# A change to a kernel

A Trainium2 kernel in raw Bass. Each change is traced through the code before it is run; then its result is given, and at the end why.

## The inputs

From the reference program:

~~~python
kernel_name = 'mk_flamingo_gated_d2_seqx_r8_c8ef26'
~~~

The reference program's inputs, by name, type and shape:

~~~text
x: float32 [64, 64, 128]
ctx_2048: float32 [64, 64, 256]
mask_BxS2_if0: int32 [64, 64]
g_xattn: float32 [2]
g_ffn: float32 [2]
L0_xattn_w_qkv: float32 [384, 128]
L0_xattn_w_proj: float32 [128, 128]
L0_xattn_b_proj: float32 [128]
L0_ffn_gate_w: float32 [128, 8]
L0_ffn_sh_gate: float32 [128, 256]
L0_ffn_sh_up: float32 [128, 256]
L0_ffn_sh_down: float32 [256, 128]
L0_ffn_rt_gate: float32 [8, 128, 256]
L0_ffn_rt_up: float32 [8, 128, 256]
L0_ffn_rt_down: float32 [8, 256, 128]
L1_xattn_W_in: float32 [128, 128]
L1_xattn_b_in: float32 [128]
L1_xattn_g_res: float32 [128]
L1_xattn_g_init: float32 [256]
L1_ffn_router_w: float32 [8, 128]
L1_ffn_router_b: float32 [8]
L1_ffn_expert_w: float32 [8, 128, 128]
L1_ffn_expert_b: float32 [8, 128]
~~~

## The kernel

This version passes the check below. Parts that the changes do not touch are left out, as marked.

~~~python
from contextlib import ExitStack
import numpy as np
import concourse.bass as bass
from concourse import mybir
F32 = mybir.dt.float32
F16 = mybir.dt.float16
BF16 = mybir.dt.bfloat16
I32 = mybir.dt.int32
U32 = mybir.dt.uint32
ALU = mybir.AluOpType
ACT = mybir.ActivationFunctionType
AX = mybir.AxisListType
ds = bass.ds
P = 128
CREDIT = 2
TURN = 4
EPS = 1e-5
class Tile:
    def __init__(self, n, turn=None, unroll=TURN):
        self.n, self.turn = n, turn
        self.t = n if turn is None else n + unroll * turn
        self.pair = n // 2 if turn is None else n // 2 + unroll // 2 * turn
        self.quad = n // 4 if turn is None else n // 4 + turn
        self.par, self.slot = n % 2, n % 4
    def cols(self, width):
        return ds(self.t * width, width)
    def done(self, per_tile=1, event=0):
        return (self.t + CREDIT) * per_tile + event + 1
    def freed(self, per_tile=1, event=0, back=None):
        back = CREDIT * per_tile if back is None else back
        return (self.t + CREDIT) * per_tile + event + 1 - back
def walk(eng, tiles, depth, step, before_loop=None, unroll=TURN):
    first = -(-depth // unroll) * unroll
    assert tiles % unroll == 0 and tiles > first
    def peeled(s):
        step(lambda lag: Tile(s - lag) if 0 <= s - lag < tiles else None)
# ... lines 37 to 40 left out
    with eng.Fori(0, (tiles - first) // unroll) as turn:
        for k in range(unroll):
            step(lambda lag: Tile(first + k - lag, turn, unroll))
    for s in range(tiles, tiles + depth):
        peeled(s)
def flamingo_gated_two_layers(nc, x, ctx_k, ctx_v_swapped, consts, gates, w_qkv, w_proj, b_proj, gate_w,
                              sh_gate_up, sh_down, rt_gate_up, rt_down, patch_mask, w_in, b_in, g_res, g_init,
                              router_w, router_b, expert_w, expert_b, out):
    NT = x.shape[1] // P
    D = P
    H, HD = 16, 8
    HG, G = 4, 4
    SEQ = 64
    E = 8
    FF = 256
    PAIRS = P // SEQ
    NS = (NT * P + E * (P - 1)) // P
    NS += -NS % TURN
    CT = 4
    NC = NT // CT
    LAGS = 6
    with ExitStack() as ctx:
        def sb(name, shape, dt=F32):
            return ctx.enter_context(nc.sbuf_tensor(name, shape, dt))
        def sem(name):
            return ctx.enter_context(nc.semaphore(name))
        X = sb("X", [P, NT * D])
        CK = sb("CK", [P, NT * D])
        CV = sb("CV", [P, NT * D])
        VALL = sb("VALL", [P, NT * D])
        CW = [P, P, P, P, E, E, NS, 1, SEQ]
        CO = [sum(CW[:i]) for i in range(len(CW))]
        cst = sb("cst", [P, sum(CW)])
        identf, upper, ones, decay, exp_no, exp_no8, tile_start, patch_no, place_no = (
# ... lines 75 to 96 left out
        qbd = arena[:, 0:4 * G * HG * P // 2].bitcast(F16).rearrange("p (s g h t) -> p s g h t", s=4, g=G, h=HG)
# ... lines 98 to 105 left out
        XN2 = VALL
        XNT = sb("XNT", [P, NT * P])
        gatew = sb("gatew", [P, 64])
        LG = onT.rearrange("p s d -> p (s d)").rearrange("p (t e) -> p t e", e=E)
        top = sb("top", [P, NT])
        score = sb("score", [P, NT])
# ... lines 112 to 118 left out
        onesf = sb("onesf", [P, E * NT])
        cnt = sb("cnt", [P, 6, E])
        cnti = sb("cnti", [P, 2, E], I32)
        posf = sb("posf", [P, NT])
        posu = sb("posu", [P, NT], U32)
# ... lines 124 to 126 left out
        shgu = sb("shgu", [P, 2 * FF])
# ... lines 128 to 132 left out
        zeros = sb("zeros", [P, 8 * D])
# ... lines 134 to 137 left out
        ssk = sb("ssk", [P, NT])
        ssv = sb("ssv", [P, 2, NT])
        sqj = sb("sqj", [P, 2, D], BF16)
        crms = sb("crms", [P, NT])
        pm_i = sb("pm_i", [SEQ, SEQ], I32)
        pm = sb("pm", [SEQ, 6, SEQ])
        pcmp = kt[0:SEQ].rearrange("p s b g t -> p (s b g t)").bitcast(BF16).rearrange("p (a b) -> p a b", a=SEQ)
# ... lines 145 to 174 left out
        plugs = nc.dram_tensor("plugs", (NT * PAIRS, SEQ), F32).ap()
# ... lines 176 to 179 left out
        def twice_over(src):
            return src.unsqueeze(2).to_broadcast([P, H, 2, HD])
# ... lines 182 to 184 left out
        x_in = [sem(f"x_in{c}") for c in range(3)]
        ck_in = [sem(f"ck_in{c}") for c in range(3)]
        cv_in = [sem(f"cv_in{c}") for c in range(3)]
        consts_in = sem("consts_in")
        weights_in = sem("weights_in")
        weights_ready = sem("weights_ready")
        pool_consts = sem("pool_consts")
        gates_ready = sem("gates_ready")
        names = ("stats moments normed var_eps rstd_ready bias_added hi_ready v_kept lo_ready "
                 "ctx_hi v_half ctx_stacked xnT_done qkv_done xnT_kept qk_turned ctx_turned q_kept q_spread "
                 "k_kept ctx_kept scored maxed max_turned max_kept scored_t exped v_spread averaged "
                 "o_kept o_turned recip_ready o_normed on_turned on_kept projected x_updated")
        S = {n: sem("a_" + n) for n in names.split()}
        shift_placed = [sem("a_shift_placed0"), sem("a_shift_placed1")]
# ... lines 199 to 209 stand in the diff
        texp_ready = sem("texp_ready")
        scaled = sem("scaled")
        scattered = sem("scattered")
        for n in "gated lifted acted down added squared".split():
            S["h_" + n] = sem("h_" + n)
        xs_in = [sem(f"xs_in{c}") for c in range(4)]
        for n in "turned turned_kept lifted gated acted act_turned act_kept down kept".split():
            S["e_" + n] = sem("e_" + n)
        stored = sem("stored")
        y_in = [sem(f"y_in{c}") for c in range(NT // 4)]
        swapped = sem("swapped")
        swap_in = sem("swap_in")
        crms_step = sem("crms_step")
        plug_step = sem("plug_step")
        plug_out = sem("plug_out")
        plug_in = sem("plug_in")
        places_cleared = sem("places_cleared")
        rms_step = sem("rms_step")
        rms_ready = sem("rms_ready")
# ... lines 229 to 237 left out
        PLUG_STEPS = 8
        block = ctx.enter_context(nc.Block())
        def arrived(eng, sems, tile):
            if tile is not None and tile.turn is None:
                for c, (lo, _) in enumerate(TILE_CHUNKS):
                    if tile.n == lo:
                        eng.wait_ge(sems[c], 16)
                        eng.nop(nofuse=True)
        def credit(eng, *entries):
            for name, per_tile in entries:
                eng.sem_inc(S[name], CREDIT * per_tile)
        @block.sync
        def _(sp):
            sp.dma_start(X[:, 0:2 * D], x[:, 0:2 * D]).then_inc(x_in[0], 16)
            sp.dma_start(cst[:], consts).then_inc(consts_in, 16)
# ... lines 253 to 258 stand in the diff
                lo, hi = TILE_CHUNKS[c]
                if c:
# ... lines 261 to 273 stand in the diff
            def step(stage):
                a = stage(3)
                if a:
                    sp.wait_ge(S["max_kept"], a.done())
                    for hg in range(HG):
                        sp.dma_start(qbd[32 * hg + 24:32 * hg + 25, a.slot, :, hg, :],
                                     mT[HG * hg:HG * hg + G, a.par, :]).then_inc(shift_placed[a.par], 16)
            walk(sp, NT, LAGS, step)
            credit(sp, ("l_y_in", 1))
            sp.wait_ge(scattered, 16 * NT)
            def load_and_store(stage):
                l, d = stage(0), stage(7)
                if l:
                    if not (l.turn is None and l.n < 4):
                        sp.wait_ge(S["e_turned"], l.freed(back=4))
                    sp.dma_start(xs[:, l.slot, :], sorted_x[ds(l.t * P, P)]).then_inc(xs_in[l.slot], 16)
                if d:
                    sp.wait_ge(S["e_kept"], d.done())
                    sp.dma_start(sorted_y[ds(d.t * P, P)], YS[:, d.cols(D)]).then_inc(stored, 16)
            walk(sp, NS, 7, load_and_store)
            for c in range(NT // 4):
                sp.wait_ge(y_in[c], 64)
                sp.sem_inc(S["l_y_in"], 4)
            def store_out(stage):
                o = stage(9)
                if o:
                    sp.wait_ge(S["l_out_ready"], o.done())
                    sp.dma_start(out[:, o.cols(D)], X[:, o.cols(D)]).then_inc(out_done, 16)
            walk(sp, NT, 9, store_out)
            sp.wait_ge(out_done, 16 * NT)
        @block.gpsimd
# ... lines 305 to 318 stand in the diff
                if m:
                    pool.wait_ge(S["r_moments"], m.done())
                    pool.tensor_tensor(ve2[:, m.par:m.par + 1], mv2[:, m.par, 1:2], epsc[:], ALU.add)\
                        .then_inc(S["r_var_eps"], 1)
                    pool.tensor_copy(mvr[:, ds(m.t, 1)], mv2[:, m.par, 0:1])
                    pool.wait_ge(S["r_var_eps"], m.done())
                    pool.tensor_tensor(rstdr[:, ds(m.t, 1)], ve2[:, m.par:m.par + 1], halfneg[:], ALU.pow)\
                        .then_inc(S["r_copied"], 1)
                if a:
                    arrived(pool, cv_in, a)
                    pool.wait_ge(S["v_kept"], a.done())
                    pool.wait_ge(S["averaged"], a.freed(4, 3))
                    if f:
                        pool.wait_ge(S["bias_added"], f.freed(back=1))
                    for half in range(2):
                        if half:
                            pool.wait_ge(S["v_half"], a.done())
                        rows = slice(64 * half, 64 * half + 64)
                        pool.tensor_copy(vp[rows, a.par, half, :, 0:HD],
                                         VALL[rows, a.cols(D)].rearrange("p (h d) -> p h d", h=H))
                        pool.tensor_copy(vp[rows, a.par, 1 - half, :, 0:HD],
                                         CV[rows, a.cols(D)].rearrange("p (h d) -> p h d", h=H))\
                            .then_inc(S["v_spread" if half else "v_half"], 1)
                    pool.wait_ge(S["v_spread"], a.done())
                if l:
                    pool.wait_ge(S["moments"], l.done())
                    pool.tensor_tensor(ve[:, l.par:l.par + 1], mv[:, l.par, 1:2], epsc[:], ALU.add)\
                        .then_inc(S["var_eps"], 1)
                    pool.wait_ge(S["var_eps"], l.done())
                    pool.tensor_tensor(rstd[:, l.par:l.par + 1], ve[:, l.par:l.par + 1], halfneg[:], ALU.pow)\
                        .then_inc(S["rstd_ready"], 1)
                if f:
                    pool.wait_ge(S["normed"], f.done())
                    if f.turn is None and f.n == 0:
                        pool.wait_ge(weights_ready, 3)
                    xt = X[:, f.cols(D)]
                    pool.tensor_tensor(xt, xt, bproj[:], ALU.add).then_inc(S["bias_added"], 1)
            def loads():
                pool.wait_ge(cv_in[2], 16)
            walk(pool, NT, LAGS + 1, step, loads)
            pool.wait_ge(late_in, 16 * 11)
            pool.wait_ge(gates_ready, 1)
            for w, k in ((shd, 2), (rdn, 2), (binB, 1), (ginit, 1), (w1, 3)):
                pool.tensor_scalar(w[:], w[:], tgate[:, k:k + 1], None, ALU.mult).then_inc(late_ready, 1)
            pool.tensor_scalar(winT[:], winT[:], gres[:], tgate[:, 1:2], ALU.mult, ALU.mult).then_inc(late_ready, 1)
            pool.wait_ge(zeroed, 16 * (NS // 8))
            for t in range(NT):
                if t % 8 == 0:
                    pool.wait_ge(scaled, t // 8 + 1)
                pool.indirect_dma_start(out=sorted_x, out_offset=bass.IndirectOffsetOnAxis(ap=posu[:, t:t + 1], axis=0),
                                        in_=XN2[:, t * D:t * D + D], in_offset=None).then_inc(scattered, 16)
            pool.wait_ge(S["h_lifted"], Tile(NC - 1).done(2, 1))
            pool.memset(XNT[:], -1.0).then_inc(places_cleared, 1)
            pool.wait_ge(places_cleared, 1)
            pool.wait_ge(plug_step, PLUG_STEPS)
            pool.dma_start(plugs, pm[:, 5, :]).then_inc(plug_out, 16)
            pool.wait_ge(plug_out, 16)
            for q in range(PAIRS):
                rows = slice(SEQ * q, SEQ * q + SEQ)
                pool.dma_start(XNT[rows].rearrange("p (t s) -> p t s", t=NT)[:, :, SEQ * q:SEQ * q + SEQ],
                               plugs.rearrange("(t q) s -> q t s", q=PAIRS)[q:q + 1].to_broadcast([SEQ, NT, SEQ]))\
                    .then_inc(plug_in, 16)
            pool.wait_ge(S["h_squared"], Tile(NC - 1).done(2 * CT, 2 * CT - 1))
# ... lines 382 to 387 stand in the diff
            for t in range(NT):
                pool.indirect_dma_start(out=XN2[:, t * D:t * D + D], out_offset=None, in_=sorted_y,
                                        in_offset=bass.IndirectOffsetOnAxis(ap=posu[:, t:t + 1], axis=0))\
                    .then_inc(y_in[t // 4], 16)
            for h in range(2):
                half = slice(h * NT // 2, (h + 1) * NT // 2)
                pool.wait_ge(rms_ready, h + 1)
                pool.tensor_tensor(rr[:, half], rchain[:, 1, half], halfneg[:].to_broadcast([P, NT // 2]), ALU.pow)\
                    .then_inc(rms_step, 1)
            credit(pool, ("l_var_eps", 1), ("l_rstd", 1), ("l_added", 1))
            def last_step(stage):
                f, a = stage(1), stage(3)
                if f:
                    pool.wait_ge(S["l_hn_ready"], f.done())
                    if f.turn is None and f.n == 0:
                        pool.wait_ge(S["c_put"], Tile(NT - 1).done())
                    pool.tensor_tensor(X[:, f.cols(D)], X[:, f.cols(D)], DP[:, f.cols(D)], ALU.add)\
                        .then_inc(S["l_added"], 1)
                if a:
                    pool.wait_ge(S["l_moments2"], a.done())
                    pool.tensor_tensor(ve[:, a.par:a.par + 1], mv2[:, a.par, 1:2], epsc[:], ALU.add)\
# ... lines 409 to 414 left out
        def _(act):
            credit(act, ("xnT_kept", 1), ("exped", 4), ("on_kept", 1), ("hi_ready", 1), ("v_kept", 1),
                   ("max_kept", 1), ("o_kept", 1), ("ctx_hi", 1), ("q_kept", 1))
            act.wait_ge(consts_in, 32)
# ... lines 419 to 428 left out
            def step(stage):
# ... lines 430 to 438 left out
                if f:
# ... lines 440 to 442 left out
                    if f.turn is None and f.n == 0:
                        act.wait_ge(pool_consts, 2)
# ... lines 445 to 447 left out
                if f:
                    act.wait_ge(S["qk_turned"], f.freed())
                    act.wait_ge(S["qkv_done"], f.done())
                    for w in range(2):
                        src = PS[:, 4, P * (1 + w):P * (2 + w)].rearrange("p (h d) -> p h d", h=H)
                        last = nc.scalar.copy(hi_twice(f.par, w), twice_over(src))
                    last.then_inc(S["hi_ready"], 1)
# ... lines 455 to 461 left out
                if a:
                    if not (a.turn is None and a.n < 2):
# ... lines 464 to 471 left out
            credit(act, ("r_kept", 1), ("r_xnT_kept", 1), ("h_gated", 2), ("h_squared", 2 * CT),
                   ("e_turned_kept", 1), ("e_gated", 1),
                   ("e_act_kept", 1), ("c_dp_kept", 1), ("l_copied", 1), ("l_hn_ready", 1), ("l_hnT_kept", 1), ("l_xnT_kept", 1),
                   ("l_mask_kept", 1))
            def router_step(stage):
                f = stage(1)
                if f:
                    act.wait_ge(S["r_normed"], f.done())
                    nc.scalar.copy(XN2[:, f.cols(D)], xn[:, f.par, :]).then_inc(S["r_kept"], 1)
                    act.wait_ge(S["r_routed"], f.freed())
                    act.wait_ge(S["r_xnT_done"], f.done())
                    nc.scalar.copy(xnT[:, f.par, :], PS[:, f.par, 0:P])
                    nc.scalar.copy(XNT[:, f.cols(P)], PS[:, f.par, 0:P]).then_inc(S["r_xnT_kept"], 1)
# ... lines 485 to 490 stand in the diff
                    for i in range(2):
                        act.wait_ge(S["h_lifted"], c.done(2, i))
                        act.wait_ge(S["h_acted"], c.freed(2, i, back=2))
                        nc.scalar.activation(sg[:, i, :], PS[:, 2 * i, :], ACT.Silu).then_inc(S["h_gated"], 1)
                    for q in range(CT):
                        for half, ss in ((CK, ssk[:, ds(c.t * CT + q, 1)]), (CV, ssv[:, 0, ds(c.t * CT + q, 1)])):
                            k = int(half is CV)
                            act.wait_ge(S["h_squared"], c.freed(2 * CT, 2 * q + k, back=2))
                            nc.scalar.activation(sqj[:, k, :], half[:, ds((c.t * CT + q) * D, D)], ACT.Square,
                                                 accum_out=ss).then_inc(S["h_squared"], 1)
            walk(act, NC, 1, shared_step, unroll=2)
            def sorted_step(stage):
                f, s, a = stage(2), stage(3), stage(4)
# ... lines 504 to 517 left out
            def context_step(stage):
# ... lines 519 to 523 left out
                if s:
                    act.wait_ge(S["l_moments"], s.done())
                    nc.scalar.copy(mvl[:, ds(s.t, 1), :], mv[:, s.par, :].unsqueeze(1)).then_inc(S["l_copied"], 1)
            walk(act, NT, 3, context_step)
            act.wait_ge(mean_ready, 1)
            def last_step(stage):
                l, f, b, m = stage(0), stage(1), stage(5), stage(7)
                if l:
                    act.wait_ge(S["l_hnT_done"], l.freed())
                    nc.scalar.activation(hn[:, l.par, :], X[:, l.cols(D)], ACT.Identity, bias=mrr[:, ds(l.t, 1)],
                                         scale=rr[:, ds(l.t, 1)]).then_inc(S["l_hn_ready"], 1)
                if f:
                    act.wait_ge(S["l_mixed"], f.freed())
                    act.wait_ge(S["l_hnT_done"], f.done())
                    nc.scalar.copy(hnT[:, f.par, :], PS[:, 0, 0:P]).then_inc(S["l_hnT_kept"], 1)
                if b:
                    if not (b.turn is None and b.n < 2):
                        act.wait_ge(S["l_masked"], b.freed(back=4))
                    act.wait_ge(S["l_xnT_done"], b.done())
                    nc.scalar.copy(xnT4[:, b.slot, :], PS[:, 2, 0:P]).then_inc(S["l_xnT_kept"], 1)
                if m:
                    act.wait_ge(S["l_summed"], m.freed())
                    act.wait_ge(S["l_mask_turned"], m.done())
                    nc.scalar.copy(mask1T[:, m.par, :], bank16(0)[0:E, 512:512 + P]).then_inc(S["l_mask_kept"], 1)
            walk(act, NT, 9, last_step)
        @block.vector
        def _(dve):
# ... lines 551 to 556 stand in the diff
            dve.tensor_scalar(wqkv[:, 0:D], wqkv[:, 0:D], float(HD) ** -0.5, None, ALU.mult)
            dve.wait_ge(gates_ready, 1)
# ... lines 559 to 564 stand in the diff
                                  AX.X, ALU.max, negate=True).then_inc(S["maxed"], 1)
            def step(stage):
                l, f, s, a, n, m = (stage(i) for i in (0, 1, 2, 3, 6, 7))
                if m:
                    dve.wait_ge(S["x_updated"], m.done())
                    dve.nop(nofuse=True)
                    dve.bn_stats(str_[:, m.par, :], X[:, m.cols(D)]).then_inc(S["r_stats"], 1)
                if a:
                    max_chunk(a, 0)
                    max_chunk(a, 1)
                if m:
                    dve.wait_ge(S["r_copied"], m.freed())
                    dve.wait_ge(S["r_stats"], m.done())
                    dve.nop(nofuse=True)
                    dve.bn_aggr(mv2[:, m.par, :], str_[:, m.par, :])\
                        .then_inc(S["r_moments"], 1)
                if l:
                    arrived(dve, x_in, l)
                    dve.bn_stats(st[:, l.par, :], X[:, l.cols(D)]).then_inc(S["stats"], 1)
# ... lines 584 to 586 left out
                if s:
                    dve.wait_ge(S["q_kept"], s.done())
                    for b in range(2):
                        src = bank16(5)[:, 512:1024].rearrange("p (g t) -> p g t", g=G)[:, :, 64 * b:64 * b + 64]
                        last = dve.tensor_copy(kt[:, s.slot, b, :, 64 * b:64 * b + 64], src)
                    last.then_inc(S["k_kept"], 1)
                if s:
                    dve.wait_ge(S["ctx_turned"], s.done())
                    for b in range(2):
                        src = bank16(6)[:, 0:512].rearrange("p (g t) -> p g t", g=G)[:, :, 64 * b:64 * b + 64]
                        last = dve.tensor_copy(kt[:, s.slot, b, :, 64 * (1 - b):128 - 64 * b], src)
                    last.then_inc(S["ctx_kept"], 1)
                if s:
                    for hg in range(HG):
                        rows = slice(32 * hg, 32 * hg + 32)
                        last = dve.tensor_copy(qbd[rows, s.slot, :, hg, :], qc[rows])
                    last.then_inc(S["q_spread"], 1)
                if a:
                    max_chunk(a, 2)
                if n:
# ... lines 607 to 610 left out
                    dve.tensor_tensor(on[:, n.par, :].rearrange("p (h d) -> p h d", h=H), o[:, :, 0:HD],
                                      rden[:, n.par, :].unsqueeze(2).to_broadcast([P, H, HD]), ALU.mult)\
# ... lines 613 to 624 left out
                if l:
                    dve.wait_ge(S["xnT_done"], l.freed())
                    dve.wait_ge(S["rstd_ready"], l.done())
                    dve.tensor_scalar(xn[:, l.par, :], X[:, l.cols(D)], mv[:, l.par, 0:1],
                                      rstd[:, l.par:l.par + 1], ALU.subtract, ALU.mult).then_inc(S["normed"], 1)
                if n:
                    dve.wait_ge(S["bias_added"], n.done())
                    dve.wait_ge(S["projected"], n.done())
                    dve.tensor_tensor(X[:, n.cols(D)], PS[:, 6, P:2 * P], X[:, n.cols(D)], ALU.add)\
# ... lines 634 to 639 left out
            def router_step(stage):
                l, a = stage(0), stage(3)
                if l:
                    if l.turn is None and l.n == 0:
                        dve.wait_ge(S["r_copied"], Tile(NT - 1).done())
                    dve.wait_ge(S["r_xnT_done"], l.freed())
                    dve.wait_ge(S["r_kept"], l.freed())
                    dve.tensor_scalar(xn[:, l.par, :], X[:, l.cols(D)], mvr[:, ds(l.t, 1)],
                                      rstdr[:, ds(l.t, 1)], ALU.subtract, ALU.mult).then_inc(S["r_normed"], 1)
                if a:
                    dve.wait_ge(S["r_routed"], a.done())
                    dve.tensor_copy(LG[:, ds(a.t, 1), :], PS[:, 2 + a.par, 0:E].unsqueeze(1))\
                        .then_inc(S["r_logits"], 1)
            walk(dve, NT, 3, router_step)
            chained = [0]
            def then(ins):
                chained[0] += 1
                ins.then_inc(sort_step, 1)
                dve.wait_ge(sort_step, chained[0])
            def over_tiles(a):
                return a.unsqueeze(2).to_broadcast([P, E, NT])
            dve.wait_ge(S["r_logits"], Tile(NT - 1).done())
            then(dve.tensor_reduce(top[:], LG[:], AX.X, ALU.max))
            then(dve.tensor_tensor(isel[:], LG[:], top[:].unsqueeze(2).to_broadcast([P, NT, E]), ALU.is_equal))
            no8 = exp_no8.unsqueeze(1).to_broadcast([P, NT, E])
            then(dve.tensor_tensor(isel[:], isel[:], no8, ALU.mult))
# ... lines 666 to 672 stand in the diff
            then(dve.tensor_copy(tot[:], PS[:, 5, 0:E * NT].rearrange("p (e t) -> p e t", e=E)))
            then(dve.tensor_tensor_scan(run[:].rearrange("p e t -> p (e t)"), onesf[:],
                                        tot[:].rearrange("p e t -> p (e t)"), 0.0, ALU.mult, ALU.add))
            then(dve.tensor_reduce(cnt[:, 0, :], tot[:], AX.X, ALU.add))
            then(dve.tensor_scalar(cnti[:, 0, :], cnt[:, 0, :], float(P - 1), None, ALU.add))
            then(dve.tensor_scalar(cnti[:, 1, :], cnti[:, 0, :], 7, 7, ALU.logical_shift_right, ALU.logical_shift_left))
            then(dve.tensor_copy(cnt[:, 1, :], cnti[:, 1, :]))
            then(dve.tensor_tensor_scan(cnt[:, 2, :], onesf[:, 0:E], cnt[:, 1, :], 0.0, ALU.mult, ALU.add))
            then(dve.tensor_tensor(cnt[:, 3, :], cnt[:, 2, :], cnt[:, 1, :], ALU.subtract))
            then(dve.tensor_tensor(cnt[:, 4, :], cnt[:, 0, :], run[:, :, NT - 1], ALU.subtract))
            then(dve.tensor_tensor(cnt[:, 5, :], cnt[:, 3, :], cnt[:, 4, :], ALU.add))
            then(dve.tensor_tensor(run[:], run[:], tot[:], ALU.subtract))
            then(dve.tensor_tensor(run[:], PS[:, 4, 0:E * NT].rearrange("p (e t) -> p e t", e=E), run[:], ALU.add))
            then(dve.tensor_tensor(run[:], run[:], over_tiles(cnt[:, 5, :]), ALU.add))
# ... lines 687 to 697 stand in the diff
            digits = texpf[:].rearrange("p (s k) -> p s k", k=4)
            for k in range(1, 4):
                then(dve.scalar_tensor_tensor(out=digits[:, :, 0], in0=digits[:, :, k], scalar=float(E ** k),
                                              in1=digits[:, :, 0], op0=ALU.mult, op1=ALU.add))
            dve.tensor_copy(texp[:], digits[:, :, 0]).then_inc(texp_ready, 1)
            def shared_step(stage):
                c, d = stage(0), stage(1)
                if c:
                    for i in range(2):
                        if i == 0:
                            dve.wait_ge(S["h_down"], c.freed())
                        dve.wait_ge(S["h_gated"], c.done(2, i))
                        dve.tensor_tensor(hact[:, c.par, i, :], PS[:, 2 * i + 1, :], sg[:, i, :], ALU.mult)\
                            .then_inc(S["h_acted"], 1)
                if d:
                    dve.wait_ge(S["h_down"], d.done())
# ... lines 714 to 741 stand in the diff
                s, d = stage(3), stage(6)
                if d:
                    dve.wait_ge(S["e_down"], d.done())
                    dve.tensor_copy(YS[:, d.cols(D)], PS[:, 6 + d.par, 0:D]).then_inc(S["e_kept"], 1)
                if s:
                    dve.wait_ge(S["e_act_turned"], s.freed())
                    dve.wait_ge(S["e_gated"], s.done())
                    dve.tensor_tensor(hact[:, s.par, 0, 0:FF], PS[:, 2 + s.par, FF:2 * FF], sg[:, s.par, 0:FF],
                                      ALU.mult).then_inc(S["e_acted"], 1)
            walk(dve, NS, 7, sorted_step)
            dve.wait_ge(crms_step, 3)
            dve.wait_ge(plug_in, 32)
            dve.wait_ge(late_ready, 6)
            def context_step(stage):
                l, f, s, a = (stage(i) for i in range(4))
                if l:
                    dve.wait_ge(S["c_depooled"], l.freed())
                    dve.scalar_tensor_tensor(out=hp[:, l.par, :], in0=CK[:, l.cols(D)], scalar=crms[:, ds(l.t, 1)],
                                             in1=ginit[:], op0=ALU.mult, op1=ALU.mult).then_inc(S["c_hp_ready"], 1)
                if f:
                    dve.wait_ge(S["c_placed"], f.freed())
                    dve.tensor_scalar(pick[:, f.par, :], XNT[:, f.cols(P)], patch_no, None, ALU.is_equal)\
                        .then_inc(S["c_picked"], 1)
                if l:
                    dve.wait_ge(S["l_y_in"], l.done())
                    dve.tensor_tensor(X[:, l.cols(D)], X[:, l.cols(D)], XN2[:, l.cols(D)], ALU.add)\
# ... lines 768 to 774 left out
                if f:
                    dve.wait_ge(S["l_x2"], f.done())
                    dve.nop(nofuse=True)
                    dve.bn_stats(st[:, f.par, :], X[:, f.cols(D)]).then_inc(S["l_stats"], 1)
                if a:
                    dve.wait_ge(S["c_placed"], a.done())
                    dve.tensor_tensor(DP[:, a.cols(D)], PS[:, 2 + a.par, 0:D], binB[:], ALU.add)\
                        .then_inc(S["c_put"], 1)
            walk(dve, NT, 3, context_step)
            dve.wait_ge(S["l_copied"], Tile(NT - 1).done())
            var = mvl[:, :, 1]
            dve.tensor_scalar(rchain[:, 0, :], var, EPS, EPS, ALU.add, ALU.mult).then_inc(rms_eps, 1)
            dve.wait_ge(rms_eps, 1)
            for h in range(2):
                half = slice(h * NT // 2, (h + 1) * NT // 2)
                dve.tensor_tensor(rchain[:, 1, half], rchain[:, 0, half], mvl[:, half, 1], ALU.add)\
                    .then_inc(rms_ready, 1)
            dve.wait_ge(rms_step, 2)
            dve.scalar_tensor_tensor(out=mrr[:], in0=mvl[:, :, 0], scalar=-1.0, in1=rr[:], op0=ALU.mult,
                                     op1=ALU.mult).then_inc(mean_ready, 1)
            def last_step(stage):
                a, b, r, m, o = (stage(i) for i in (3, 4, 6, 7, 9))
                if a:
                    dve.wait_ge(S["l_added"], a.done())
                    dve.wait_ge(S["l_mixed"], a.done())
                    dve.tensor_tensor(X[:, a.cols(D)], PS[:, 1, 0:D], X[:, a.cols(D)], ALU.add).then_inc(S["l_x3"], 1)
                if b:
                    dve.wait_ge(S["l_xnT_done"], b.freed())
                    dve.wait_ge(S["l_rstd"], b.done())
                    dve.tensor_scalar(xn[:, b.par, :], X[:, b.cols(D)], mv2[:, b.par, 0:1], rstd[:, b.par:b.par + 1],
                                      ALU.subtract, ALU.mult).then_inc(S["l_normed"], 1)
                if r:
                    dve.wait_ge(S["l_routed"], r.done())
                    dve.tensor_tensor(lg1[:, r.par, :], PS[:, 3, 0:E], rb1[:], ALU.add).then_inc(S["l_lg"], 1)
                if a:
                    dve.wait_ge(S["l_x3"], a.done())
                    dve.nop(nofuse=True)
                    dve.bn_stats(st[:, a.par, :], X[:, a.cols(D)]).then_inc(S["l_stats2"], 1)
# ... lines 813 to 824 left out
                if m:
                    dve.wait_ge(S["l_spread"], m.done())
                    dve.wait_ge(S["l_summed"], m.freed())
                    dve.tensor_tensor(z[:, m.par], PS[:, 4:6, :].rearrange("p b (e t) -> p (b e) t", t=P),
                                      xnT4[:, m.slot, :].unsqueeze(1).to_broadcast([P, E, P]), ALU.mult)\
# ... lines 830 to 833 left out
                if o:
                    dve.wait_ge(S["l_summed"], o.done())
                    dve.tensor_tensor(X[:, o.cols(D)], PS[:, 6 + o.par, 0:D], X[:, o.cols(D)], ALU.add)\
                        .then_inc(S["l_out_ready"], 1)
                if r:
# ... lines 839 to 841 left out
                    dve.tensor_scalar(mask1[:, r.par, 0, :], exp_no, ixf[:, r.par, 0:1], None, ALU.is_equal)\
                        .then_inc(S["l_mk0"], 1)
                    dve.wait_ge(S["l_mk0"], r.done())
                    dve.scalar_tensor_tensor(out=mask1[:, r.par, 1, :], in0=exp_no, scalar=ixf[:, r.par, 1:2],
                                             in1=mask1[:, r.par, 0, :], op0=ALU.is_equal, op1=ALU.add)\
# ... lines 847 to 849 left out
        def _(pe):
# ... lines 851 to 854 left out
            pe.wait_ge(pool_consts, 2)
            def scores_for_max(a, j):
# ... lines 857 to 861 left out
                for hg in range(HG):
                    for b in range(2):
                        last = nc.tensor.matmul(PS[64 * b:64 * b + 64, j % 2, hg * P:hg * P + P],
                                                qbd[:, a.slot, j, hg, 64 * b:64 * b + 64], kt[:, a.slot, b, j, :],
                                                start=True, stop=True)
                last.then_inc(S["scored"], 1)
            def scores_by_key(b, j):
# ... lines 869 to 872 left out
                for g2 in range(2):
                    g = 2 * (j % 2) + g2
                    last = nc.tensor.matmul(PS[:, 2 + j % 2, 256 * g2:256 * g2 + 256], kt[:, b.slot, seq, g, :],
                                            qbd[:, b.slot, g, :, SEQ * seq:SEQ * seq + SEQ], start=True, stop=True)
                last.then_inc(S["scored_t"], 1)
            def average(b, j):
# ... lines 879 to 883 left out
                for g2 in range(2):
                    g = 2 * (j % 2) + g2
                    for hg in range(HG):
                        last = nc.tensor.matmul(PS[32 * hg:32 * hg + 32, 7, g * P + SEQ * seq:g * P + SEQ * seq + SEQ],
                                                vp[:, b.par, seq, g * HG + hg, :],
                                                pexp[:, j, (g2 * HG + hg) * SEQ:(g2 * HG + hg + 1) * SEQ],
                                                start=True, stop=True)
                last.then_inc(S["averaged"], 1)
            def turn_stack(s, w, bank, col, done):
                for g in range(G):
                    last = nc.tensor.transpose(
                        bank16(bank)[:, col + g * P:col + (g + 1) * P],
                        stack[:, s.par, w, g * HG:g * HG + HG, :].rearrange("p h c -> p (h c)"), ident16[:])
                if done:
                    last.then_inc(S[done], 1)
            def step(stage):
# ... lines 900 to 941 left out
                if n:
# ... lines 943 to 945 left out
                    for g in range(G):
                        last = nc.tensor.transpose(PS[:, 5, g * P:g * P + P], oS[:, n.par, g * P:g * P + P], identf)
                    last.then_inc(S["o_turned"], 1)
# ... lines 949 to 954 left out
                    nc.tensor.transpose(PS[:, 6, 0:P], on[:, n.par, :], identf).then_inc(S["on_turned"], 1)
                if b:
                    average(b, 3)
                if a:
                    pe.wait_ge(S["maxed"], a.done(4, 3))
                    nc.tensor.transpose(bank16(0)[0:H, 0:P], negm[:, a.par, :, :].rearrange("p h g -> p (h g)"),
                                        ident16[:]).then_inc(S["max_turned"], 1)
                if n:
                    pe.wait_ge(S["on_kept"], n.done())
                    nc.tensor.matmul(PS[:, 6, P:2 * P], onT[:, n.par, :], wproj[:], start=True, stop=True)\
                        .then_inc(S["projected"], 1)
            walk(pe, NT, LAGS, step)
            credit(pe, *((n, 1) for n in ("r_xnT_done r_routed h_down e_turned e_act_turned e_lifted e_down c_depooled "
# ... lines 968 to 974 stand in the diff
                    pe.wait_ge(S["r_xnT_kept"], f.freed())
                    pe.wait_ge(S["r_normed"], f.done())
                    nc.tensor.transpose(PS[:, f.par, 0:P], xn[:, f.par, :], identf).then_inc(S["r_xnT_done"], 1)
                if s:
                    pe.wait_ge(S["r_logits"], s.freed())
                    pe.wait_ge(S["r_xnT_kept"], s.done())
                    nc.tensor.matmul(PS[:, 2 + s.par, 0:64], xnT[:, s.par, :], gatew[:], start=True, stop=True)\
                        .then_inc(S["r_routed"], 1)
            walk(pe, NT, 3, router_step)
            pe.wait_ge(sort_step, 5)
            oh = onehot[:].rearrange("p e t -> p (e t)")
            nc.tensor.matmul(PS[:, 4, 0:E * NT], upper16[:], oh, start=True, stop=True)
            nc.tensor.matmul(PS[:, 5, 0:E * NT], ones16[:], oh, start=True, stop=True).then_inc(ranked, 1)
            def shared_step(stage):
                c, d = stage(0), stage(1)
                if c:
                    if c.turn is None and c.n == 0:
                        pe.wait_ge(S["r_xnT_kept"], Tile(NT - 1).done())
                        pe.wait_ge(S["r_logits"], Tile(NT - 1).done())
                    for i in range(2):
                        pe.wait_ge(S["h_acted"], c.freed(2, i, back=2))
                        rows = XNT[:, ds(c.t * CT * P, CT * P)]
                        nc.tensor.matmul(PS[:, 2 * i, :], shgu[:, i * P:i * P + P], rows, start=True, stop=True)
                        nc.tensor.matmul(PS[:, 2 * i + 1, :], shgu[:, FF + i * P:FF + i * P + P], rows,
                                         start=True, stop=True).then_inc(S["h_lifted"], 1)
                if d:
                    if d.turn is None and d.n == 0:
# ... lines 1002 to 1004 left out
                    for q in range(CT):
                        for i in range(2):
                            last = nc.tensor.matmul(PS[:, 6 + d.par, q * P:q * P + P],
                                                    hact[:, d.par, i, q * P:q * P + P], shd[:, i * D:i * D + D],
                                                    start=(i == 0), stop=(i == 1))
                    last.then_inc(S["h_down"], 1)
# ... lines 1011 to 1014 left out
            pe.wait_ge(S["h_added"], Tile(NC - 1).done())
            def sorted_step(stage):
                f, s, a, b = (stage(i) for i in range(2, 6))
                if s:
# ... lines 1019 to 1021 left out
                    nc.tensor.matmul(PS[:, 2 + s.par, :], xsT[:, s.par, :], rgu[:, ds(e_lift * (2 * FF), 2 * FF)],
# ... lines 1023 to 1027 left out
                if b:
# ... lines 1029 to 1031 left out
                    for i in range(2):
                        last = nc.tensor.matmul(PS[:, 6 + b.par, 0:D], act2T[:, b.par, i * P:i * P + P],
                                                rdn[:, ds(e_down * FF + i * D, D)], start=(i == 0), stop=(i == 1))
                    last.then_inc(S["e_down"], 1)
                if a:
                    pe.wait_ge(S["e_act_kept"], a.freed())
                    pe.wait_ge(S["e_acted"], a.done())
                    for i in range(2):
                        last = nc.tensor.transpose(PS[:, 4 + a.par, i * P:i * P + P],
                                                   hact[:, a.par, 0, i * P:i * P + P], identf)
                    last.then_inc(S["e_act_turned"], 1)
                if f:
                    if f.slot == 0:
                        pe.reg_mov(four_experts, pe.value_load(texp[0:1, ds(f.quad, 1)],
# ... lines 1046 to 1049 left out
            pe.wait_ge(S["e_kept"], Tile(NS - 1).done())
# ... lines 1051 to 1064 left out
            pe.wait_ge(S["c_put"], Tile(NT - 1).done())
            pe.wait_ge(bias_ready, 1)
            def last_step(stage):
# ... lines 1068 to 1073 left out
                if m:
                    pe.wait_ge(S["l_masked"], m.freed(back=1))
                    pe.wait_ge(S["l_mask_ready"], m.done())
                    for e in range(E):
                        last = nc.tensor.matmul(PS[:, 4 + e // 4, e % 4 * P:e % 4 * P + P],
                                                mask1[:, m.par, 1, e:e + 1].to_broadcast([P, P]), ident16[:],
                                                start=True, stop=True)
                    last.then_inc(S["l_spread"], 1)
# ... lines 1082 to 1111 left out
def constants(ns):
# ... lines 1113 to 1118 left out
    rows = (np.arange(8), np.arange(8) - 8, np.arange(ns) * P)
    return np.concatenate([np.eye(P), p[:, None] < p[None, :], np.ones((P, P)), decay]
                          + [np.broadcast_to(r, (P, r.size)) for r in rows]
                          + [p[:, None] % 64, np.broadcast_to(np.arange(64), (P, 64))], 1).astype(np.float32)
def kernel(**inputs):
# ... lines 1124 to 1134 left out
    arrays = {
# ... lines 1136 to 1143 left out
        "gate_w": pad64(i["L0_ffn_gate_w"]),
        "sh_gate_up": _np.concatenate([i["L0_ffn_sh_gate"], i["L0_ffn_sh_up"]], 1),
# ... lines 1146 to 1148 left out
        "patch_mask": i["mask_BxS2_if0"],
# ... lines 1150 to 1165 left out
~~~

## The check

Each version is built for the chip and then run in the instruction-level simulator with its race detector on. The run must end, and the outputs must be finite and agree with the reference within bounds. A version can fail by a data race, a semaphore race, a deadlock, NaN or inf, wrong values, a read of memory that it has not written, or a refusal by the build. The simulator fills memory that was never written with NaN and refuses most reads of bytes that still belong to an earlier tile. The race detector takes semaphore waits and drains, with what follows from them, as order. Queue order serves between TensorE's matmuls and transposes, except in the row-tile case below; on another engine it does not order a compute instruction's write after an earlier compute instruction's read, whatever the distance. It also counts as data races, when nothing orders them, two engines on one PSUM bank and 32-partition quadrant, reads included; two matmuls from different row tiles of one tiling mode into one bank and quadrant; and two Pool instructions in which different Q7 cores both read or both write the same 16 partitions, the cores being counted from each operand's start partition. A wait on an engine's compute instruction covers its earlier compute instructions. Most reads of SBUF or PSUM bytes last written under another tensor's name are refused, padding included.

## Change 1, to the kernel above

~~~diff
--- before.py
+++ after.py
@@ -199,11 +199,11 @@
         for n in "stats moments var_eps copied normed kept xnT_done xnT_kept routed logits".split():
             S["r_" + n] = sem("r_" + n)
         more_in = sem("more_in")
+        mask_in = sem("mask_in")
         late_in = sem("late_in")
         late_ready = sem("late_ready")
         bias_ready = sem("bias_ready")
         zeroed = sem("zeroed")
-        zero_tile = sem("zero_tile")
         sort_step = sem("sort_step")
         score_ready = sem("score_ready")
         ranked = sem("ranked")
@@ -253,6 +253,7 @@
             sp.dma_start(CK[:, 0:2 * D], ctx_k[:, 0:2 * D]).then_inc(ck_in[0], 16)
             sp.dma_start(wqkv[:], w_qkv).then_inc(weights_in, 16)
             sp.dma_start(gate[:], gates).then_inc(consts_in, 16)
+            sp.dma_start(pm_i[:], patch_mask).then_inc(mask_in, 16)
             sp.dma_start(wproj[:], w_proj).then_inc(weights_in, 16)
             sp.dma_start(bproj[:], b_proj).then_inc(weights_in, 16)
             for c in range(3):
@@ -261,13 +262,13 @@
                     sp.dma_start(X[:, lo * D:hi * D], x[:, lo * D:hi * D]).then_inc(x_in[c], 16)
                     sp.dma_start(CK[:, lo * D:hi * D], ctx_k[:, lo * D:hi * D]).then_inc(ck_in[c], 16)
                 sp.dma_start(CV[:, lo * D:hi * D], ctx_v_swapped[:, lo * D:hi * D]).then_inc(cv_in[c], 16)
-            for dst, src in ((gatew, gate_w), (shgu, sh_gate_up), (pm_i, patch_mask)):
+            for dst, src in ((gatew, gate_w), (shgu, sh_gate_up)):
                 sp.dma_start(dst[:], src).then_inc(more_in, 16)
             for dst, src in ((shd, sh_down), (rgu, rt_gate_up), (rdn, rt_down), (winT, w_in), (binB, b_in),
                              (gres, g_res), (ginit, g_init), (rw1, router_w), (rb1, router_b), (w1, expert_w),
                              (b1, expert_b)):
                 sp.dma_start(dst[:], src).then_inc(late_in, 16)
-            sp.wait_ge(zero_tile, 1)
+            sp.wait_ge(pool_consts, 2)
             sx = sorted_x.rearrange("(c p r) d -> c p (r d)", p=P, r=8)
             for c in range(NS // 8):
                 sp.dma_start(sx[c], zeros[:]).then_inc(zeroed, 16)
@@ -305,14 +306,13 @@
         def _(pool):
             credit(pool, ("rstd_ready", 1), ("var_eps", 1), ("bias_added", 1), ("v_spread", 1),
                    ("v_half", 1), ("r_copied", 1), ("r_var_eps", 1))
-            pool.memset(zeros[:], 0.0).then_inc(zero_tile, 1)
             pool.memset(halfneg[:], -0.5)
             pool.memset(epsc[:], EPS)
             pool.memset(stack[:], 0.0)
             pool.memset(vp[:], 1.0).then_inc(pool_consts, 1)
             pool.wait_ge(pool_consts, 1)
             pool.memset(stack[:, :, 1:3, :, 24:25], 1.0)
-            pool.memset(qbd, 0.0).then_inc(pool_consts, 1)
+            pool.memset(zeros[:], 0.0).then_inc(pool_consts, 1)
             pool.wait_ge(pool_consts, 2)
             def step(stage):
                 l, f, a, m = stage(0), stage(1), stage(4), stage(7)
@@ -382,6 +382,10 @@
             for q in range(PAIRS):
                 pool.dma_start(ssv[SEQ * q:SEQ * q + SEQ, 1, :], ssv[SEQ * (1 - q):SEQ * (2 - q), 0, :])\
                     .then_inc(swap_in, 16)
+            pool.wait_ge(swap_in, 32)
+            pool.tensor_tensor(crms[:], ssk[:], ssv[:, 1, :], ALU.add).then_inc(crms_step, 1)
+            pool.wait_ge(crms_step, 1)
+            pool.tensor_scalar(crms[:], crms[:], 0.5 / D, EPS, ALU.mult, ALU.add).then_inc(crms_step, 1)
             pool.wait_ge(crms_step, 2)
             pool.tensor_tensor(crms[:], crms[:], halfneg[:].to_broadcast([P, NT]), ALU.pow).then_inc(crms_step, 1)
             pool.wait_ge(stored, 16 * NS)
@@ -485,6 +489,13 @@
             walk(act, NT, 3, router_step)
             act.wait_ge(sort_step, 1)
             nc.scalar.activation(score[:], top[:], ACT.Sigmoid).then_inc(score_ready, 1)
+            act.wait_ge(score_ready, 1)
+            act.wait_ge(S["r_kept"], Tile(NT - 1).done())
+            with act.Fori(0, NT // 8) as turn:
+                for k in range(8):
+                    row = XN2[:, ds((turn * 8 + k) * D, D)]
+                    last = nc.scalar.activation(row, row, ACT.Copy, scale=score[:, ds(turn * 8 + k, 1)])
+                last.then_inc(scaled, 1)
             def shared_step(stage):
                 c = stage(0)
                 if c:
@@ -551,6 +562,7 @@
             credit(dve, ("stats", 1), ("moments", 1), ("normed", 1), ("lo_ready", 2), ("ctx_stacked", 1),
                    ("q_spread", 1), ("k_kept", 1), ("ctx_kept", 1), ("maxed", 4), ("recip_ready", 1),
                    ("o_normed", 1), ("x_updated", 1), ("r_stats", 1), ("r_moments", 1))
+            dve.memset(qbd, 0.0)
             dve.wait_ge(consts_in, 32)
             dve.tensor_copy(ident16[:], identf).then_inc(weights_ready, 1)
             dve.wait_ge(weights_in, 48)
@@ -559,6 +571,26 @@
             dve.tensor_scalar(wproj[:], wproj[:], tgate[:, 0:1], None, ALU.mult).then_inc(weights_ready, 1)
             dve.tensor_scalar(bproj[:], bproj[:], tgate[:, 0:1], None, ALU.mult).then_inc(weights_ready, 1)
             dve.wait_ge(pool_consts, 2)
+            plugged = [0]
+            def next_plug(ins):
+                plugged[0] += 1
+                ins.then_inc(plug_step, 1)
+                dve.wait_ge(plug_step, plugged[0])
+            def seq3(a, axis):
+                return a.unsqueeze(axis).to_broadcast([SEQ, SEQ, SEQ])
+            dve.wait_ge(consts_in, 32)
+            dve.wait_ge(mask_in, 16)
+            dve.memset(onesf[:], 1.0)
+            place = place_no[0:SEQ]
+            next_plug(dve.tensor_copy(pm[:, 0, :], pm_i[:]))
+            next_plug(dve.tensor_tensor_scan(pm[:, 1, :], onesf[0:SEQ, 0:SEQ], pm[:, 0, :], -1.0, ALU.mult, ALU.add))
+            next_plug(dve.tensor_scalar(pm[:, 2, :], pm[:, 1, :], 0.0, float(SEQ), ALU.is_lt, ALU.mult))
+            next_plug(dve.tensor_tensor(pm[:, 2, :], pm[:, 1, :], pm[:, 2, :], ALU.add))
+            next_plug(dve.tensor_tensor(pcmp[:], seq3(place, 2), seq3(pm[:, 2, :], 1), ALU.is_equal))
+            next_plug(dve.tensor_reduce(pm[:, 3, :], pcmp[:], AX.X, ALU.max))
+            next_plug(dve.tensor_tensor_scan(pm[:, 4, :], onesf[0:SEQ, 0:SEQ], pm[:, 3, :], -1.0, ALU.mult, ALU.add))
+            next_plug(dve.tensor_scalar(pm[:, 5, :], pm[:, 4, :], 0.0, float(SEQ - 1), ALU.max, ALU.min))
+            assert plugged[0] == PLUG_STEPS
             def max_chunk(a, j):
                 dve.wait_ge(S["scored"], a.done(4, j))
                 dve.tensor_reduce(negm[:, a.par, :, j], PS[:, j % 2, :].rearrange("p (h k) -> p h k", h=HG),
@@ -666,7 +698,6 @@
             then(dve.tensor_reduce(first8[:], isel[:], AX.X, ALU.min))
             dve.tensor_copy(upper16[:], upper)
             dve.tensor_copy(ones16[:], ones)
-            dve.memset(onesf[:], 1.0)
             then(dve.tensor_tensor(onehot[:].rearrange("p e t -> p t e"),
                                    first8[:].unsqueeze(2).to_broadcast([P, NT, E]), no8, ALU.is_equal))
             dve.wait_ge(ranked, 1)
@@ -687,11 +718,6 @@
             then(dve.tensor_tensor(run[:], run[:], onehot[:], ALU.mult))
             then(dve.tensor_reduce(posf[:], run[:].rearrange("p e t -> p t e"), AX.X, ALU.add))
             then(dve.tensor_copy(posu[:], posf[:]))
-            dve.wait_ge(score_ready, 1)
-            for c in range(NT // 8):
-                rows = XN2[:, c * 8 * D:(c + 1) * 8 * D].rearrange("p (t d) -> p t d", t=8)
-                dve.tensor_tensor(rows, rows, score[:, c * 8:(c + 1) * 8].unsqueeze(2).to_broadcast([P, 8, D]),
-                                  ALU.mult).then_inc(scaled, 1)
             then(dve.tensor_tensor(tcmp[:], tile_start.unsqueeze(2).to_broadcast([P, NS, E - 1]),
                                    cnt[:, 2, 0:E - 1].unsqueeze(1).to_broadcast([P, NS, E - 1]), ALU.is_ge))
             then(dve.tensor_reduce(texpf[:], tcmp[:], AX.X, ALU.add))
@@ -714,28 +740,6 @@
                     xc = X[:, ds(d.t * CT * D, CT * D)]
                     dve.tensor_tensor(xc, PS[:, 6 + d.par, :], xc, ALU.add).then_inc(S["h_added"], 1)
             walk(dve, NC, 1, shared_step, unroll=2)
-            plugged = [0]
-            def next_plug(ins):
-                plugged[0] += 1
-                ins.then_inc(plug_step, 1)
-                dve.wait_ge(plug_step, plugged[0])
-            def seq3(a, axis):
-                return a.unsqueeze(axis).to_broadcast([SEQ, SEQ, SEQ])
-            dve.wait_ge(more_in, 48)
-            place = place_no[0:SEQ]
-            next_plug(dve.tensor_copy(pm[:, 0, :], pm_i[:]))
-            next_plug(dve.tensor_tensor_scan(pm[:, 1, :], onesf[0:SEQ, 0:SEQ], pm[:, 0, :], -1.0, ALU.mult, ALU.add))
-            next_plug(dve.tensor_scalar(pm[:, 2, :], pm[:, 1, :], 0.0, float(SEQ), ALU.is_lt, ALU.mult))
-            next_plug(dve.tensor_tensor(pm[:, 2, :], pm[:, 1, :], pm[:, 2, :], ALU.add))
-            next_plug(dve.tensor_tensor(pcmp[:], seq3(place, 2), seq3(pm[:, 2, :], 1), ALU.is_equal))
-            next_plug(dve.tensor_reduce(pm[:, 3, :], pcmp[:], AX.X, ALU.max))
-            next_plug(dve.tensor_tensor_scan(pm[:, 4, :], onesf[0:SEQ, 0:SEQ], pm[:, 3, :], -1.0, ALU.mult, ALU.add))
-            next_plug(dve.tensor_scalar(pm[:, 5, :], pm[:, 4, :], 0.0, float(SEQ - 1), ALU.max, ALU.min))
-            assert plugged[0] == PLUG_STEPS
-            dve.wait_ge(swap_in, 32)
-            dve.tensor_tensor(crms[:], ssk[:], ssv[:, 1, :], ALU.add).then_inc(crms_step, 1)
-            dve.wait_ge(crms_step, 1)
-            dve.tensor_scalar(crms[:], crms[:], 0.5 / D, EPS, ALU.mult, ALU.add).then_inc(crms_step, 1)
             dve.wait_ge(late_in, 16 * 11)
             dve.tensor_scalar(b1[:], b1[:], tgate[0:E, 3:4], None, ALU.mult).then_inc(bias_ready, 1)
             def sorted_step(stage):
@@ -968,7 +972,7 @@
                                           "c_placed l_hnT_done l_mixed l_xnT_done l_routed l_spread l_mask_turned "
                                           "l_summed").split()), ("h_lifted", 2))
             pe.wait_ge(S["x_updated"], Tile(NT - 1).done())
-            pe.wait_ge(more_in, 48)
+            pe.wait_ge(more_in, 32)
             def router_step(stage):
                 f, s = stage(1), stage(2)
                 if f:
~~~

### Trace

1. Hunks in order.
 - `mask_in` is added and `zero_tile` removed.
 - SP loads `pm_i` early on `mask_in`. `more_in` now covers two loads. The SP wait on `zero_tile` becomes `pool_consts` 2.
 - Pool drops the `qbd` memset, and the `zeros` memset takes its place as the second `pool_consts` increment.
 - Pool gains two `crms` operations after `swap_in` 32.
 - ACT gains a loop that scales `XN2` by `score` and increments `scaled`.
 - DVE gains the `qbd` memset and, before its first walk, the `onesf` memset and eight plug steps on `pm` and `pcmp` (a view of `kt`).
 - DVE loses the late `onesf` memset, the `score_ready` wait with the `XN2` product, the late plug block and the two `crms` operations.
 - The PE wait on `more_in` goes from 48 to 32.

2. Semaphore totals for loads. `more_in` gets gatew and shgu, 2 × 16 = 32, and PE waits for 32. `mask_in` gets one DMA, 16, and DVE waits for 16. The Trainium skill's DMA page says only the full count means the data has landed, and both waits ask for the full count. This closes.

3. `zeros`. Pool runs `memset(vp).then_inc(pool_consts, 1)`, waits for 1, patches `stack`, then `memset(zeros).then_inc(pool_consts, 1)`. SP's wait for 2 precedes `sp.dma_start(sx[c], zeros[:])`. Only these two increments are printed, so the value 2 means `zeros` and everything earlier on Pool is finished. Nothing is missing here.

4. `qbd` on DVE: does its memset, which has no increment, order before its users? `next_plug` increments `plug_step` on later DVE instructions and waits for each, and a wait on an engine's compute instruction covers its earlier compute ones. So the memset is done before DVE enters `step`. DVE's `tensor_copy(qbd[rows, ...])` comes later. PE reads `qbd` behind DVE's results; the shift DMA waits on `max_kept`, which is downstream of DVE's `maxed`. The old guarantee through `pool_consts` is replaced by this chain, as far as the printed lines show.

5. Early plug steps. Inputs: `pm_i` by `mask_in` 16; `place_no` in `cst` by `consts_in` 32 (cst and gate, 2 × 16); `onesf` by the memset just ahead of the first `next_plug`, whose wait for 1 covers it before the scan reads it. Each step waits for the previous, values 1 to 8. Pool later waits `plug_step` 8 and finds it long reached.

6. `pcmp` lies in `kt[0:SEQ]`: can it damage live keys or leave stale cells? The step that reads it (`tensor_reduce` into `pm[:, 3, :]`) is waited for before the walk. Afterwards, for each slot and b, k fills columns 64b to 64b+63 and ctx the other 64, on all partitions. Every cell is rewritten under `kt` before PE reads it. In its old place `pcmp` came after the attention; the new place is before it. No conflict.

7. `crms` on Pool. `h_squared` at its last value precedes the swap DMAs; `swap_in` 32 covers both. The first add reads `ssk` (ACT, covered) and `ssv[:, 1, :]` (DMA, covered). Increments 1, 2, 3 have waits at 1 and 2 on the same queue, and DVE waits for 3. All operands are SBUF, legal for Pool. It holds.

8. ACT scaling operands. `activation(row, row, ACT.Copy, scale=score[:, ds(...)])` takes a [P, 1] scale, which the Trainium skill's ScalarE page allows as a per-partition operand. `score` is covered by `score_ready` 1. `r_kept` is waited at NT-1+2+1 = NT+2: credit 2 plus NT increments, so all `XN2` copies are done. Loop trips: turn 0 scales tiles 0 to 7 and the eighth increments `scaled` to 1; the last trip brings NT/8. The row is read and written in place by one instruction.

9. Consumers of `scaled`. Pool runs
 `if t % 8 == 0: pool.wait_ge(scaled, t // 8 + 1)`
 and then `indirect_dma_start(out=sorted_x, out_offset=IndirectOffsetOnAxis(ap=posu[:, t:t + 1], axis=0), in_=XN2[...])`. The rows of `XN2` are ordered by it: for t = 0 the value 1 covers rows 0 to 7, for t = 8 the value 2. But the DMA also reads `posu`. Who orders `posu`?

10. `posu` is written only by `then(dve.tensor_copy(posu[:], posf[:]))`, which increments `sort_step`, near the end of DVE's sort chain. Before the change, DVE executed the `XN2` product after that step's own wait, and `scaled` came from the product. Thus `scaled` 1 implied `posu` complete. The removed block carried this ordering.

11. After the change `scaled` comes from ACT. Its printed waits are `sort_step` 1 (only `top`), `score_ready` 1 and `r_kept`. None of them follows the `posu` copy, which stands behind `isel`, `first8`, `onehot`, PE's `ranked` matmuls, `tot`, `run`, the counts and the reductions.

12. Does another Pool wait close it? Between the walk and the scatter Pool waits `late_in` 176, `gates_ready` 1 and `zeroed`. `late_in` and `zeroed` count SP's DMAs, and SP issues them behind `pool_consts` at the latest. `gates_ready` belongs to the start. Pool has no wait on `sort_step`. The Pool lines here are printed in full. So the read of `posu` by the scatter and DVE's write have no path between them.

13. Timing of the same fault. ACT needs a sigmoid and eight row copies after `sort_step` 1, a few microseconds. DVE needs some twenty chained steps plus the matmuls. The scatter may well reach `posu` before it is written, giving unwritten offsets and a possible out-of-bounds index. That depends on the schedule; the missing order does not.

14. Weighing. The `pcmp`, `qbd`, `zeros` and `crms` moves hold. The `posu` read is unordered on every schedule, so a data race on SBUF is the forecast. The nearest alternative is the same access showing first as a read of unwritten memory.

Verdict before the run: it fails with a data race (chance of passing: 4 in 100).

### Result

The version read memory that it had not written, or went out of bounds.

~~~text
RuntimeError: Attempt to read data for sbuf tensor posu (id: 49) accessed memory that's uninitialized
~~~

## Trying a fix

Steps 9 to 12 already found this fault. The tensor `posu` (id 49) in the message is the offset operand of Pool's scatter. With `scaled` now coming from ACT, Pool needs its own wait for the `posu` copy, which is the 21st `then` on `sort_step`.

~~~diff
--- before.py
+++ after.py
@@ -363,4 +363,5 @@
             pool.tensor_scalar(winT[:], winT[:], gres[:], tgate[:, 1:2], ALU.mult, ALU.mult).then_inc(late_ready, 1)
             pool.wait_ge(zeroed, 16 * (NS // 8))
+            pool.wait_ge(sort_step, 21)
             for t in range(NT):
                 if t % 8 == 0:
~~~

The count runs 5 through `onehot`, 18 through the last add into `run`, then product, `posf` and `posu` at 21. DVE waits for 21 before it issues increment 22, so later increments are ordered after the counted ones. DVE's sort chain waits for nothing from the scatter, so no cycle is added. The risk is a second fault behind the first, in the moved work or its left-out neighbours; the printed orders there appear closed. Chance of passing: 87 in 100.

The patched version passed the check.

The pass confirms that the scatter's missing order on `posu` was the only fault the check met. The patch cures it: the wait orders just the needed write, and the whole change is kept. The scatter could not rightly start before `posu` exists, so no sound overlap is lost. The wait need not stand on Pool: ACT could wait for 21 before its scaling loop, and `scaled` would carry the order again. The literal 21 must be recounted whenever the sort chain changes. The moved plug, `crms` and `qbd` work passed only together; the patched version was not run on a chip.

## Why change 1 failed

The deciding rule comes from the check's description: a version can fail by a read of memory that it has not written. Before the change, a wait on DVE protected these lines: the product on `XN2` was issued only after the chain's wait on the offsets' copy, so its increment of `scaled` carried both facts.

A chip would be exposed too: the Trainium skill's overview says engines synchronize only through semaphores, so rows could be scattered by stale offsets (not run).

The trace in hindsight. The fault was found: steps 9 to 12 name the missing order on `posu`, and their reading holds. The ranking in step 14 went wrong. It put "a data race on SBUF" first and the unwritten read second, because the missing order holds on every schedule while the early read depends on timing.

Step 13 already had the evidence against that. It set ACT's sigmoid and eight row copies against "some twenty chained steps plus the matmuls", and concluded that `posu` may well be read unwritten. The exact count is 20 steps after the first. `posu` is printed with no other writer, and the simulator refuses the scatter's read of it while its bytes are unwritten. Weighing the two queues' lengths would have favoured the unwritten read before the run. What was assumed without checking is that the race report would come before the refusal.

The recounts hold: `more_in` 32, `mask_in` 16, `r_kept` NT+2 and `crms_step` 3. The trace named no second fault, and the patched version met none in the check.

To carry over. When work that raises a semaphore moves to another engine, list everything the old increment implied through its queue, here `posu`, and check each reader. If the unordered write is the buffer's only one and its queue is much the longer, forecast an unwritten read ahead of a race.
